# Gated cross-attention block with a shared and top-two routed expert feed-forward

A Trainium2 kernel in raw Bass, and a series of changes to it. Each change is traced through the code, then its result is given.

`attention_pass` walks tiles of 128 tokens with one hand-synchronised stream per engine: Sync moves data, the tensor engine projects, transposes and forms scores into PSUM, and the scalar, vector and Pool engines normalise, exponentiate and split values into high and low parts. Each step works on neighbouring tiles at once, so the argument `t` enters nearly every semaphore count. `x1` and the split, normalised tokens go out through DRAM scratch to `ffn_pass`. That pass first computes the routing and turns the weights through four rotating banks of `hb` (`prep_turned`, `prep_high`, `prep_low`), then runs 17 hidden chunks per group of 512 tokens and accumulates the shared and expert outputs in `acc`. Within each pass, ordering between engines, and between dependent vector instructions, is by explicit semaphore increments and waits.

## The inputs

The reference program's inputs, by name, type and shape:

~~~text
x: float32 [64, 64, 256]
ctx_2048: float32 [64, 64, 256]
mask_1xSxS2_ff0: float32 [1, 64, 64]
g_xattn: float32 [1]
g_ffn: float32 [1]
L0_xattn_Wq: float32 [256, 2048]
L0_xattn_bq: float32 [2048]
L0_xattn_Wk: float32 [256, 512]
L0_xattn_bk: float32 [512]
L0_xattn_Wv: float32 [256, 512]
L0_xattn_bv: float32 [512]
L0_xattn_Wo: float32 [2048, 256]
L0_xattn_qn_w: float32 [128]
L0_xattn_kn_w: float32 [128]
L0_ffn_gate_w: float32 [8, 256]
L0_ffn_expert_fc1: float32 [8, 176, 256]
L0_ffn_expert_fc2: float32 [8, 176, 256]
L0_ffn_expert_proj: float32 [8, 256, 176]
L0_ffn_shared_fc1: float32 [704, 256]
L0_ffn_shared_fc2: float32 [704, 256]
L0_ffn_shared_proj: float32 [256, 704]
L0_ffn_shared_gate_w: float32 [1, 256]
~~~

## The kernel

This version passes the check below. Parts that the changes do not touch are left out, as marked.

~~~python
from contextlib import ExitStack
import numpy as np
import concourse.bass as bass
from concourse import mybir
F32 = mybir.dt.float32
F32R = mybir.dt.float32r
F16 = mybir.dt.float16
BF16 = mybir.dt.bfloat16
ACT = mybir.ActivationFunctionType
ALU = mybir.AluOpType
AX = mybir.AxisListType
P = 128
C = 256
KC = C // P
HD = 128
NH = 16
NKV = 4
GQ = NH // NKV
SEQ = 64
BANK = 512
Q8 = 8
QF = NH * HD
KVF = NKV * HD
LN_EPS = 1e-5
RMS_EPS = 1e-6
QK_GAIN = 8192.0
NE = 8
F_SHARED = 704
F_MOE = 176
SH_CHUNKS = -(-F_SHARED // P)
EX_CHUNKS = NE * F_MOE // P
CHUNKS = SH_CHUNKS + EX_CHUNKS
SH_TAIL = F_SHARED - (SH_CHUNKS - 1) * P
GROUP = 512
GT = GROUP // P
def wait_for(eng, sem, value):
    if not isinstance(value, int) or value > 0:
        eng.wait_ge(sem, value)
def three_products(eng, out, stat_hi, stat_lo, mov_hi, mov_lo, first, last):
    eng.matmul(out, stat_hi, mov_hi, start=first, stop=False)
    eng.matmul(out, stat_hi, mov_lo, start=False, stop=False)
    return eng.matmul(out, stat_lo, mov_hi, start=False, stop=last)
def expert_spans(chunk):
    spans, at = [], chunk * P
    while at < (chunk + 1) * P:
        end = min((at // F_MOE + 1) * F_MOE, (chunk + 1) * P)
        spans.append((at // F_MOE, at - chunk * P, end - chunk * P))
        at = end
    return spans
def attention_pass(nc, ins, kept, scratch):
    x_tok = ins["x"].rearrange("b s c -> (b s) c")
    ctx_tok = ins["ctx"].rearrange("b s c -> (b s) c")
    T = x_tok.shape[0] // P
    x1_dram, x2h_dram, x2l_dram = scratch["x1"], scratch["x2h"], scratch["x2l"]
    ident, logits = kept["ident"], kept["logits"]
    with ExitStack() as es:
        def sb(name, shape, dt=F32):
            return es.enter_context(nc.sbuf_tensor(name, shape, dt))
        def sem(name):
            return es.enter_context(nc.semaphore(name))
# ... lines 61 to 64 left out
        mask = sb("mask", [P, SEQ])
        gate_rows = sb("gate_rows", [NE + 1, C])
        gate_t = sb("gate_t", [P, KC, NE + 1])
        norm_rows = sb("norm_rows", [P, 2, HD])
        norm_cols = sb("norm_cols", [P, 2])
# ... lines 70 to 83 left out
        sumsq = sb("sumsq", [P, NH + NKV])
        meansq = sb("meansq", [P, NH + NKV])
        rnorm = sb("rnorm", [P, NH + NKV])
        v32 = sb("v32", [P, KVF])
        v_own = sb("v_own", [P, 2, 2, KVF], F32R)
        v_other = sb("v_other", [P, 2, 2, KVF], F32R)
        qt_h, qt_l = sb("qt_h", [P, NH, P], F16), sb("qt_l", [P, NH, P], F16)
        kt_h, kt_l = sb("kt_h", [P, NKV, P], F16), sb("kt_l", [P, NKV, P], F16)
        probs = sb("probs", [P, NH, SEQ])
        row_max = sb("row_max", [P, NH])
        row_sum = sb("row_sum", [P, NH])
        row_inv = sb("row_inv", [P, NH])
        pt_h, pt_l = sb("pt_h", [P, 2, GQ, P], F32R), sb("pt_l", [P, 2, GQ, P], F32R)
        ot_h, ot_l = sb("ot_h", [P, NH, P], F32R), sb("ot_l", [P, NH, P], F32R)
        x1 = sb("x1", [P, 2, C])
        stats2 = sb("stats2", [P, 6])
        moments2 = sb("moments2", [P, 2])
        rstd2 = sb("rstd2", [P, 2])
        spacer = sb("spacer", [P, 2])
        xn2 = sb("xn2", [P, C])
        x2t = sb("x2t", [P, KC, P])
        x2_h, x2_l = sb("x2_h", [P, 2, KC, P], F32R), sb("x2_l", [P, 2, KC, P], F32R)
        tanh_g = kept["tanh_g"]
        work = es.enter_context(nc.psum_tensor("work", [P, 5, BANK], F32))
        turn = es.enter_context(nc.psum_tensor("turn", [P, 2, BANK], F32))
        yb = es.enter_context(nc.psum_tensor("yb", [P, BANK], F32))
        consts_in = sem("consts_in")
        bias_in = sem("bias_in")
        raw_in = [sem(f"raw_in{i}") for i in range(2)]
        raw_h = sem("raw_h")
        raw_l = sem("raw_l")
        ident_zero, ident_done = sem("ident_zero"), sem("ident_done")
        pool_consts = sem("pool_consts")
        w_step = sem("w_step")
        gates_done = sem("gates_done")
        gate_turned, gate_split = sem("gate_turned"), sem("gate_split")
        x_in = [sem(f"x_in{i}") for i in range(2)]
        xr_in = [sem(f"xr_in{i}") for i in range(2)]
        x_stats, x_moments, x_vareps, x_rstd = sem("x_stats"), sem("x_moments"), sem("x_vareps"), sem("x_rstd")
        xn_ready, x_turned, x_high, x_split = sem("xn_ready"), sem("x_turned"), sem("x_high"), sem("x_split")
        proj_done = sem("proj_done")
# ... lines 125 to 136 left out
        y_done, x1_ready = sem("y_done"), sem("x1_ready")
        x2_stats, x2_moments, x2_vareps, x2_rstd = (
            sem("x2_stats"), sem("x2_moments"), sem("x2_vareps"), sem("x2_rstd"))
        xn2_ready, x2_turned, x2_copied, x2_high, x2_split = (
            sem("xn2_ready"), sem("x2_turned"), sem("x2_copied"), sem("x2_high"), sem("x2_split"))
# ... lines 142 to 144 left out
        stage = [qk[:, 0:QF], es.enter_context(nc.sbuf_tensor("stage", [P, QF], F32))[:, :]]
# ... lines 146 to 163 left out
        for n, piece in enumerate(pieces):
            s = stage_of[n]
            before = raw_count[s][-1][1] if raw_count[s] else 0
            raw_count[s].append((n, before + 16 * len(piece[3])))
        raw_ready = {n: (s, c) for s in range(2) for n, c in raw_count[s]}
        WO_FIRST = 3
        def at(k, p, ahead):
            q = p + ahead
            return k + q // 2, q % 2
        def turns(step):
            def run(eng):
# ... lines 175 to 182 left out
        def has(t, ahead):
            return not isinstance(t, int) or 0 <= t + ahead < T
        block = es.enter_context(nc.Block())
        @block.sync
        def _(sp):
            def load_tile(k, p, t):
                rows = bass.ds(t * P, P)
                sp.dma_start(xt[:, p, :], x_tok[rows, :]).then_inc(x_in[p], 16)
                sp.dma_start(ct[:, p, :], ctx_tok[rows, :]).then_inc(x_in[p], 16)
            def load_piece(n):
                s = stage_of[n]
                earlier = [m for m in range(n) if stage_of[m] == s]
                if earlier:
                    sp.wait_ge(raw_l, earlier[-1] + 1)
                for part, src in pieces[n][3]:
                    sp.dma_start(part(stage[s]), src).then_inc(raw_in[s], 16)
            load_tile(0, 0, 0)
            load_piece(0)
            load_piece(1)
            sp.dma_start(mask[0:SEQ, :], ins["mask"][0, :, :]).then_inc(consts_in, 16)
            sp.dma_start(mask[SEQ:P, :], ins["mask"][0, :, :]).then_inc(consts_in, 16)
            for n, w in enumerate((ins["qn"], ins["kn"])):
                sp.dma_start(norm_rows[:, n, :], w.partition_broadcast(P)).then_inc(consts_in, 16)
                sp.dma_start(norm_cols[:, n:n + 1], w.rearrange("(p a) -> p a", a=1)).then_inc(consts_in, 16)
            sp.dma_start(gate_rows[0:NE, :], ins["gate_w"]).then_inc(consts_in, 16)
            sp.dma_start(gate_rows[NE:NE + 1, :], ins["shared_gate_w"]).then_inc(consts_in, 16)
            for n, g in enumerate((ins["g_xattn"], ins["g_ffn"])):
                sp.dma_start(kept["gates"][:, n:n + 1], g.partition_broadcast(P)).then_inc(consts_in, 16)
            at_col = 0
            for b in (ins["bq"], ins["bk"], ins["bv"]):
                n = b.shape[0]
                sp.dma_start(bias[:, at_col:at_col + n], b.partition_broadcast(P)).then_inc(bias_in, 16)
                at_col += n
            load_tile(0, 1, 1)
            for n in range(2, len(pieces)):
                load_piece(n)
            def step(k, p, t):
                if has(t, 2):
                    wait_for(sp, xn_ready, t + 1)
                    wait_for(sp, x_turned, t + 1)
                    load_tile(*at(k, p, 2), t + 2)
                if has(t, 0):
                    wait_for(sp, x1_ready, t - 1)
                    sp.dma_start(xr[:, p, :], x_tok[bass.ds(t * P, P), :]).then_inc(xr_in[p], 16)
                    wait_for(sp, v_split, t + 1)
                    wait_for(sp, pv_done, t * 4 - 4)
                    half = P // 2
                    sp.dma_start(v_other[0:half, p, :, :].bitcast(F32), v_own[half:P, p, :, :].bitcast(F32)).then_inc(v_swapped[p], 16)
                    sp.dma_start(v_other[half:P, p, :, :].bitcast(F32), v_own[0:half, p, :, :].bitcast(F32)).then_inc(v_swapped[p], 16)
                if has(t, -1):
                    pk, pp = at(k, p, -1)
                    cols = bass.ds(t * P - P, P)
                    sp.wait_ge(x1_ready, t)
                    sp.wait_ge(x2_split, t)
                    sp.dma_start(x1_dram[cols, :], x1[:, pp, :]).then_inc(x1_out[pp], 16)
                    sp.dma_start(x2h_dram[:, :, cols].rearrange("k p n -> p k n"),
                                 x2_h[:, pp, :, :].bitcast(F32)).then_inc(x2_out[pp], 16)
                    sp.dma_start(x2l_dram[:, :, cols].rearrange("k p n -> p k n"),
                                 x2_l[:, pp, :, :].bitcast(F32)).then_inc(x2_out[pp], 16)
            turns(step)(sp)
            for p in range(2):
                sp.wait_ge(x1_out[p], 16 * T // 2)
                sp.wait_ge(x2_out[p], 32 * T // 2)
# ... lines 246 to 285 left out
            def step(k, p, t):
                if has(t, -1):
                    shift(t - 1, 0)
                    shift(t - 1, 1)
                if has(t, 1):
                    reciprocal_std(t + 1)
                if has(t, 0):
                    rms_norm(t, 0)
                if has(t, -1):
                    normalise_probs(t - 1, 0)
                if has(t, 0):
                    rms_norm(t, 1)
                if has(t, -1):
                    normalise_probs(t - 1, 1)
                if has(t, 0):
                    for j in range(2, 5):
                        rms_norm(t, j)
                    pool.wait_ge(v_high, t + 1)
                    pool.tensor_tensor(v_own[:, p, 1, :], v32[:, :], v_own[:, p, 0, :],
                                       ALU.subtract).then_inc(v_split, 1)
                if has(t, -1):
                    pool.wait_ge(x2_moments, t)
                    wait_for(pool, xn2_ready, t - 1)
                    pool.tensor_tensor(rstd2[:, 0:1], moments2[:, 1:2], eps[:, 0:1], ALU.add).then_inc(x2_vareps, 1)
                    pool.wait_ge(x2_vareps, t)
                    pool.tensor_tensor(rstd2[:, 1:2], rstd2[:, 0:1], neg_half[:, 0:1], ALU.pow
                                       ).then_inc(x2_rstd, 1)
            turns(step)(pool)
        @block.scalar
        def _(act):
            act.wait_ge(consts_in, 16 * 10)
            act.activation(tanh_g[:, :], kept["gates"][:, :], ACT.Tanh).then_inc(gates_done, 1)
            def split_high(n):
                s, count = raw_ready[n]
                view, high, low, _ = pieces[n]
                act.wait_ge(raw_in[s], count)
                act.activation(high, view(stage[s]), ACT.Copy).then_inc(raw_h, 1)
            def x_highs(t):
                act.wait_ge(x_turned, t + 1)
                wait_for(act, proj_done, t * 6)
                act.activation(xc_h[:, :, :, :], turn_x, ACT.Copy).then_inc(x_high, 1)
# ... lines 327 to 335 left out
            def exponents(t, u):
                heads = slice(u * Q8, u * Q8 + Q8)
                act.wait_ge(shifted, t * 2 + (u + 1))
                act.activation(probs[:, heads, :], probs[:, heads, :], ACT.Exp).then_inc(expd, 1)
# ... lines 340 to 342 left out
            x_highs(0)
            for n in range(2, len(pieces)):
                split_high(n)
            act.wait_ge(gate_turned, 1)
            act.activation(gate_t[:, :, :], yb[:, 0:KC * (NE + 1)].rearrange("p (k n) -> p k n", k=KC),
                           ACT.Copy).then_inc(gate_split, 1)
            turn_x = turn[:, 0, :].rearrange("p (s k n) -> p s k n", s=2, k=KC)
            def step(k, p, t):
                if has(t, 0):
                    squares(t, 0)
                if has(t, -1):
                    exponents(t - 1, 0)
                if has(t, 0):
                    squares(t, 1)
                    squares(t, 2)
                if has(t, -1):
                    exponents(t - 1, 1)
                if has(t, -2):
                    act.wait_ge(lg_done, t - 1)
                    act.activation(logits[:, bass.ds(t - 2, 1), :], yb[:, 0:NE + 1].unsqueeze(1), ACT.Copy
                                   ).then_inc(lg_taken, 1)
                if has(t, 0):
                    squares(t, 3)
                    squares(t, 4)
                if has(t, 1):
                    x_highs(t + 1)
                if has(t, 0):
                    act.wait_ge(proj_taken, t * 6 + 6)
                    wait_for(act, pv_done, t * 4 - 4)
                    act.activation(v_own[:, p, 0, :], v32[:, :], ACT.Copy).then_inc(v_high, 1)
                if has(t, -1):
                    for u in range(2):
                        act.wait_ge(p_turned, t * 2 + (u - 1))
                        wait_for(act, pv_done, t * 4 - 4)
                        act.activation(pt_h[:, u, :, :], turn[:, 1 - u, :].rearrange("p (i n) -> p i n", i=GQ),
                                       ACT.Copy).then_inc(p_high, 1)
                    for g in range(NKV):
                        act.wait_ge(pv_done, t * 4 + (g - 3))
                        wait_for(act, y_done, t - 1)
                        act.activation(ot_h[:, GQ * g:GQ * g + GQ, :],
                                       work[:, 1 + g, :].rearrange("p (i n) -> p i n", i=GQ),
                                       ACT.Copy).then_inc(o_high, 1)
                if has(t, 0):
                    act.wait_ge(qk_turned, t * 5 + 1)
                    wait_for(act, s_done, t * 2)
                    act.activation(kt_h[:, :, :], turn[:, 1, :].rearrange("p (h n) -> p h n", h=NKV),
                                   ACT.Copy, scale=w_small[:, 7:8]).then_inc(qk_high, 1)
                    for j in range(4):
                        act.wait_ge(qk_turned, t * 5 + (j + 2))
                        act.activation(qt_h[:, 4 * j:4 * j + 4, :],
                                       turn[:, j % 2, :].rearrange("p (h n) -> p h n", h=4),
                                       ACT.Copy).then_inc(qk_high, 1)
                if has(t, -1):
                    pk, pp = at(k, p, -1)
                    act.wait_ge(x2_turned, t)
                    wait_for(act, lg_done, t - 1)
                    turned = yb[:, C:2 * C].rearrange("p (k n) -> p k n", k=KC)
                    act.activation(x2t[:, :, :], turned, ACT.Copy).then_inc(x2_copied, 1)
                    wait_for(act, x2_out[pp], pk * 32)
                    act.activation(x2_h[:, pp, :, :], turned, ACT.Copy).then_inc(x2_high, 1)
            turns(step)(act)
        @block.vector
        def _(dve):
            def split_low(n):
                s, _ = raw_ready[n]
                view, high, low, _ = pieces[n]
                dve.wait_ge(raw_h, n + 1)
                dve.tensor_tensor(low, view(stage[s]), high, ALU.subtract).then_inc(raw_l, 1)
            def x_statistics(k, p, t):
                dve.wait_ge(x_in[p], k * 32 + 32)
                wait_for(dve, x_moments, t)
                dve.bn_stats(stats[:, :], xt[:, p, :]).then_inc(x_stats, 1)
                wait_for(dve, xn_ready, t)
                dve.wait_ge(x_stats, t * 2 + 1)
                dve.memset(spacer[:, 0:1], 0.0).then_inc(x_stats, 1)
                dve.bn_aggr(moments[:, :], stats[:, :]).then_inc(x_moments, 1)
            def x_normalise(k, p, t):
                dve.wait_ge(x_rstd, t + 1)
                wait_for(dve, x_turned, t)
                dve.tensor_scalar(xn[:, :], xt[:, p, :], moments[:, 0:1], rstd[:, 1:2],
                                  ALU.subtract, ALU.mult).then_inc(xn_ready, 1)
            def x_lows(t, bank):
                dve.wait_ge(x_high, t + 1)
                dve.tensor_tensor(xc_l[:, :, :, :], turn[:, bank, :].rearrange("p (s k n) -> p s k n", s=2, k=KC),
                                  xc_h[:, :, :, :], ALU.subtract).then_inc(x_split, 1)
            def add_bias(t, j):
                dve.wait_ge(proj_done, t * 6 + (j + 1))
                if j == 0:
                    wait_for(dve, qk_turned, t * 5)
                if j == 5:
                    wait_for(dve, v_split, t)
                col = QF if j == 0 else QF + KVF if j == 5 else (j - 1) * BANK
                dst = v32[:, :] if j == 5 else qk[:, col:col + BANK]
                dve.tensor_tensor(dst, work[:, j % 5, :], bias[:, col:col + BANK], ALU.add
                                  ).then_inc(proj_taken, 1)
# ... lines 438 to 471 left out
            dve.reciprocal(w_small[:, 5:6], w_small[:, 4:5]).then_inc(w_step, 1)
            dve.tensor_scalar(w_small[:, 6:7], w_small[:, 4:5], float(np.float32(1.0) / np.sqrt(np.float32(HD))),
                              HD / QK_GAIN ** 2, ALU.mult, ALU.mult).then_inc(w_step, 1)
            dve.wait_ge(w_step, 8)
# ... lines 476 to 479 left out
            dve.wait_ge(bias_in, 48)
            for n in range(2, len(pieces)):
                split_low(n)
            dve.wait_ge(w_step, 9)
            dve.wait_ge(gates_done, 1)
            def step(k, p, t):
# ... lines 486 to 507 left out
                if has(t, -1):
                    for u in range(2):
                        dve.wait_ge(p_high, t * 2 + (u - 1))
                        dve.tensor_tensor(pt_l[:, u, :, :], turn[:, 1 - u, :].rearrange("p (i n) -> p i n", i=GQ),
                                          pt_h[:, u, :, :], ALU.subtract).then_inc(p_split, 1)
                    for g in range(NKV):
                        heads = slice(GQ * g, GQ * g + GQ)
                        dve.wait_ge(o_high, t * 4 + (g - 3))
                        dve.tensor_tensor(ot_l[:, heads, :], work[:, 1 + g, :].rearrange("p (i n) -> p i n", i=GQ),
                                          ot_h[:, heads, :], ALU.subtract).then_inc(o_split, 1)
                    dve.wait_ge(y_done, t)
                    dve.wait_ge(xr_in[pp], pk * 16 + 16)
                    wait_for(dve, x1_out[pp], pk * 16)
                    dve.scalar_tensor_tensor(x1[:, pp, :], yb[:, 0:C], tanh_g[:, 0:1], xr[:, pp, :],
                                             ALU.mult, ALU.add).then_inc(x1_ready, 1)
                    dve.wait_ge(x1_ready, t)
                    wait_for(dve, x2_moments, t - 1)
                    dve.bn_stats(stats2[:, :], x1[:, pp, :]).then_inc(x2_stats, 1)
                    wait_for(dve, xn2_ready, t - 1)
                    dve.wait_ge(x2_stats, t * 2 - 1)
                    dve.memset(spacer[:, 1:2], 0.0).then_inc(x2_stats, 1)
                    dve.bn_aggr(moments2[:, :], stats2[:, :]).then_inc(x2_moments, 1)
                if has(t, 0):
                    dve.wait_ge(qk_high, t * 5 + 1)
                    dve.scalar_tensor_tensor(kt_l[:, :, :], turn[:, 1, :].rearrange("p (h n) -> p h n", h=NKV),
                                             w_small[:, 7:8], kt_h[:, :, :], ALU.mult, ALU.subtract
                                             ).then_inc(qk_split, 1)
                for j in range(4):
                    if j == 2 and has(t, -1):
                        dve.wait_ge(x2_rstd, t)
                        wait_for(dve, x2_turned, t - 1)
                        dve.tensor_scalar(xn2[:, :], x1[:, pp, :], moments2[:, 0:1], rstd2[:, 1:2],
                                          ALU.subtract, ALU.mult).then_inc(xn2_ready, 1)
                    if has(t, 0):
                        dve.wait_ge(qk_high, t * 5 + (j + 2))
                        dve.tensor_tensor(qt_l[:, 4 * j:4 * j + 4, :],
                                          turn[:, j % 2, :].rearrange("p (h n) -> p h n", h=4),
                                          qt_h[:, 4 * j:4 * j + 4, :], ALU.subtract).then_inc(qk_split, 1)
                if has(t, 0):
# ... lines 547 to 554 left out
        def _(pe):
# ... lines 556 to 562 left out
            def project(t, j):
                if j in (0, 1, 2):
                    wait_for(pe, s_taken, t * 4 - 2 if j < 2 else t * 4)
                if j == 0:
                    pe.wait_ge(x_split, t + 1)
                if j == 4:
                    wait_for(pe, o_split, t * 4 - 4)
                if j == 5:
                    pe.wait_ge(proj_taken, t * 6 + 1)
                if isinstance(t, int) and t == 0:
                    pe.wait_ge(raw_l, 1 if j in (0, 5) else WO_FIRST)
                src = 1 if j in (0, 5) else 0
                w_h, w_l = (wkv_h, wkv_l) if j in (0, 5) else (wq_h, wq_l)
                col = {0: 0, 5: KVF}.get(j, (j - 1) * BANK)
                for kc in range(KC):
# ... lines 578 to 581 left out
            def turn_heads(j):
                col = QF if j == 0 else (j - 1) * BANK
                bank = 1 if j == 0 else (j - 1) % 2
                for i in range(4):
                    ins_ = pe.transpose(turn[:, bank, i * P:i * P + P], qk[:, col + i * HD:col + (i + 1) * HD],
                                        ident[:, :])
                ins_.then_inc(qk_turned, 1)
# ... lines 589 to 595 left out
            def weighted_values(p, g):
# ... lines 597 to 599 left out
                for b in range(2):
                    v = v_own if b == slot else v_other
                    cols = slice(b * SEQ, b * SEQ + SEQ)
                    ins_ = three_products(
# ... lines 604 to 613 left out
            def step(k, p, t):
# ... lines 615 to 628 left out
                if has(t, -1):
# ... lines 630 to 647 left out
                    if isinstance(t, int) and t == 1:
                        pe.wait_ge(raw_l, len(pieces))
                        pe.wait_ge(gate_split, 1)
                    wait_for(pe, lg_taken, t - 1)
# ... lines 652 to 687 left out
def ffn_pass(nc, ins, kept, scratch, out):
    T = kept["logits"].shape[1]
    NG = T // GT
# ... lines 691 to 693 left out
    with ExitStack() as es:
        def sb(name, shape, dt=F32):
            return es.enter_context(nc.sbuf_tensor(name, shape, dt))
        def sem(name):
            return es.enter_context(nc.semaphore(name))
        w12_h, w12_l = sb("w12_h", [P, CHUNKS, 2 * KC, P], F32R), sb("w12_l", [P, CHUNKS, 2 * KC, P], F32R)
        wp_h, wp_l = sb("wp_h", [P, CHUNKS, C], F32R), sb("wp_l", [P, CHUNKS, C], F32R)
        RAW = 4
# ... lines 702 to 717 left out
        hb = es.enter_context(nc.psum_tensor("hb", [P, 4, BANK], F32))
        acc = es.enter_context(nc.psum_tensor("acc", [P, 4, BANK], F32))
# ... lines 720 to 742 left out
        def rows_of(c):
            return SH_TAIL if c == SH_CHUNKS - 1 else P
        def prep_views(n, high_or_low):
            kind, c = prep[n]
            bank = hb[:, n % 4, :]
            if kind == "fc":
                dst = (w12_h, w12_l)[high_or_low]
                r = rows_of(c)
                return [(bank.rearrange("p (m f) -> p m f", m=2 * KC)[:, :, 0:r], dst[:, c, :, 0:r])]
            dst = (wp_h, wp_l)[high_or_low]
            return [(bank[0:rows_of(m), i * C:(i + 1) * C], dst[0:rows_of(m), m, :]) for i, m in enumerate(c)]
        def steps(step):
            def run(eng):
                step(0, 0, 0)
                step(0, 1, 1)
                with eng.Fori(1, NG // 2) as k:
                    step(k, 0, k * 2)
                    step(k, 1, k * 2 + 1)
                step(NG // 2, 0, NG)
            return run
        def has(n, ahead):
            return not isinstance(n, int) or 0 <= n + ahead < NG
        block = es.enter_context(nc.Block())
        @block.sync
        def _(sp):
            def load_fc(c):
                slot = c % RAW
                if c >= RAW:
                    sp.wait_ge(prep_turned, fill_of_fc[c - RAW] + 1)
                shared, r0 = c < SH_CHUNKS, (c if c < SH_CHUNKS else c - SH_CHUNKS) * P
                for f, w in enumerate(fc_rows[0 if shared else 1]):
                    sp.dma_start(raw_fc[0:rows_of(c), slot, f, :], w[r0:r0 + rows_of(c), :]
                                 ).then_inc(fc_in[slot], 16)
# ... lines 776 to 780 left out
            def load_residual(p, n):
                sp.dma_start(xy[:, p, :, :], x1_dram[bass.ds(n * GROUP, GROUP), :].rearrange(
                    "(j p) c -> p j c", p=P)).then_inc(xy_in[p], 16)
# ... lines 784 to 792 left out
            for kc in range(KC):
                sp.dma_start(raw_ep[:, kc, :].rearrange("p (e f) -> p e f", e=NE),
                             ins["expert_proj"][:, kc * P:(kc + 1) * P, :].rearrange("e p f -> p e f")
                             ).then_inc(proj_in, 16)
# ... lines 797 to 805 left out
            def step(k, p, n, more):
                q = 1 - p
                if has(n, 0) and more:
                    wait_for(sp, h2_done, n * CHUNKS)
                    load_tokens(q, n + 1)
                    if isinstance(n, int) and n == 0:
                        sp.wait_ge(prep_turned, len(prep))
                    wait_for(sp, weighed, n * EX_CHUNKS)
                    load_weights_of_tokens(q, n + 1)
                if has(n, -1):
                    before = k - 1 if p == 0 else k
                    sp.wait_ge(ex_taken, n * GT)
                    sp.dma_start(out_tok[bass.ds(n * GROUP - GROUP, GROUP), :].rearrange("(j p) c -> p j c", p=P),
                                 xy[:, q, :, :]).then_inc(y_out[q], 16)
                    sp.wait_ge(y_out[q], before * 16 + 16)
                if has(n, 0) and more:
                    load_residual(q, n + 1)
            step(0, 0, 0, True)
            step(0, 1, 1, True)
            with sp.Fori(1, NG // 2 - 1) as k:
                step(k, 0, k * 2, True)
                step(k, 1, k * 2 + 1, True)
            step(NG // 2 - 1, 0, NG - 2, True)
            step(NG // 2 - 1, 1, NG - 1, False)
            step(NG // 2, 0, NG, False)
        @block.gpsimd
        def _(pool):
            def step(k, p, n):
                if not has(n, 0):
                    return
                pool.wait_ge(wt_in[p], (k * 16 + 16) * sum(len(expert_spans(cc)) for cc in range(EX_CHUNKS)))
                for cc in range(EX_CHUNKS):
                    c = SH_CHUNKS + cc
                    par = (p + c) % 2
                    pool.wait_ge(silu_done, n * CHUNKS + (c + 1))
                    pool.tensor_tensor(act_s[:, par, :], act_s[:, par, :], weight[:, p, cc, :], ALU.mult
                                       ).then_inc(weighed, 1)
            steps(step)(pool)
        @block.scalar
        def _(act):
            act.wait_ge(route, 2)
            act.activation(prob[:, :, :], prob[:, :, :], ACT.Exp).then_inc(route_exp, 1)
            act.activation(col["sig"][:, :].unsqueeze(2), logits[:, :, NE:NE + 1], ACT.Exp, scale=-1.0
                           ).then_inc(gate_exp, 1)
            for n in range(len(prep)):
                act.wait_ge(prep_turned, n + 1)
                for src, dst in prep_views(n, 0):
                    ins_ = act.activation(dst, src, ACT.Copy)
                ins_.then_inc(prep_high, 1)
            def step(k, p, n):
                for c in range(CHUNKS):
                    m = n * CHUNKS + c
                    par = (p + c) % 2
                    if has(n, 0):
                        act.wait_ge(h1_done, m + 1)
                        wait_for(act, h_done, m - 1)
                        act.activation(act_s[:, par, :], hb[:, 2 * par, :], ACT.Silu).then_inc(silu_done, 1)
                    if has(n, 0) and (c > 0 or has(n, -1)) or (c == 0 and has(n, -1)):
                        act.wait_ge(h_done, m)
                        wait_for(act, down_done, m - 2)
                        act.activation(hid_h[:, 1 - par, :], hid[:, 1 - par, :], ACT.Copy).then_inc(hid_high, 1)
            steps(step)(act)
        @block.vector
        def _(dve):
            c = SH_CHUNKS - 1
            for w in (w12_h, w12_l):
                dve.memset(w[:, c, :, SH_TAIL:P].bitcast(F32), 0.0).then_inc(zeroed, 1)
            for w in (wp_h, wp_l):
                dve.memset(w[SH_TAIL:P, c, :].bitcast(F32), 0.0).then_inc(zeroed, 1)
            for e in range(NE):
                dve.memset(kept["rank"][:, e:e + 1], float(NE - e)).then_inc(desc_ready, 1)
            chain = 0
            def link(ins_):
                nonlocal chain
                chain += 1
                ins_.then_inc(route, 1)
                dve.wait_ge(route, chain)
            wide = lambda t: t[:, :].unsqueeze(2).broadcast_to([P, T, NE])
            rank = kept["rank"][:, :].unsqueeze(1).broadcast_to([P, T, NE])
            expert_logits = logits[:, :, 0:NE]
            link(dve.tensor_reduce(col["max"][:, :], expert_logits, AX.X, ALU.max))
            link(dve.tensor_tensor(prob[:, :, :], expert_logits, wide(col["max"]), ALU.subtract))
            dve.wait_ge(route_exp, 1)
            link(dve.tensor_reduce(col["sum"][:, :], prob[:, :, :], AX.X, ALU.add))
            link(dve.reciprocal(col["inv"][:, :], col["sum"][:, :]))
            link(dve.tensor_tensor(prob[:, :, :], prob[:, :, :], wide(col["inv"]), ALU.mult))
            dve.wait_ge(desc_ready, NE)
            for pick, left in ((pick1, prob), (pick2, comb)):
                link(dve.tensor_reduce(col["top"][:, :], left[:, :, :], AX.X, ALU.max))
                link(dve.tensor_tensor(hit[:, :, :], left[:, :, :], wide(col["top"]), ALU.is_equal))
                link(dve.tensor_tensor(hit[:, :, :], hit[:, :, :], rank, ALU.mult))
                link(dve.tensor_reduce(col["place"][:, :], hit[:, :, :], AX.X, ALU.max))
                link(dve.tensor_tensor(pick[:, :, :], hit[:, :, :], wide(col["place"]), ALU.is_equal))
# ... lines 899 to 906 left out
            link(dve.tensor_scalar(sgate[:, :], col["sig"][:, :], tanh_g[:, 1:2], None, ALU.mult))
            for n in range(len(prep)):
                dve.wait_ge(prep_high, n + 1)
                for (src, low), (_, high) in zip(prep_views(n, 1), prep_views(n, 0)):
                    ins_ = dve.tensor_tensor(low, src, high, ALU.subtract)
                ins_.then_inc(prep_low, 1)
            dve.wait_ge(comb_turned, 1)
            dve.tensor_copy(comb_t[:, :, :], hb[:, COMB_BANK, 0:T * NE].rearrange("p (h n) -> p h n", n=P)
                            ).then_inc(comb_copied, 1)
            def step(k, p, n):
                for c in range(CHUNKS):
                    m = n * CHUNKS + c
                    par = (p + c) % 2
                    if has(n, 0):
                        dve.wait_ge(h2_done, m + 1)
                        if c < SH_CHUNKS:
                            dve.wait_ge(silu_done, m + 1)
                        else:
                            dve.wait_ge(weighed, n * EX_CHUNKS + (c - SH_CHUNKS + 1))
                        wait_for(dve, hid_low, m - 1)
                        dve.tensor_tensor(hid[:, par, :], hb[:, 2 * par + 1, :], act_s[:, par, :], ALU.mult
                                          ).then_inc(h_done, 1)
                    if has(n, 0) and (c > 0 or has(n, -1)) or (c == 0 and has(n, -1)):
                        dve.wait_ge(hid_high, m)
                        dve.tensor_tensor(hid_l[:, 1 - par, :], hid[:, 1 - par, :], hid_h[:, 1 - par, :],
                                          ALU.subtract).then_inc(hid_low, 1)
                    if c == 3 and has(n, -1):
                        dve.wait_ge(down_done, n * CHUNKS)
                        for j in range(GT):
                            dve.scalar_tensor_tensor(
                                xy[:, 1 - p, j, :], acc[:, 2 + j // 2, (j % 2) * C:(j % 2 + 1) * C],
                                tanh_g[:, 1:2], xy[:, 1 - p, j, :], ALU.mult, ALU.add).then_inc(ex_taken, 1)
                    if c == SH_CHUNKS + 3 and has(n, 0):
                        dve.wait_ge(down_done, n * CHUNKS + SH_CHUNKS)
                        dve.wait_ge(xy_in[p], k * 16 + 16)
                        for j in range(GT):
                            dve.scalar_tensor_tensor(
                                xy[:, p, j, :], acc[:, j // 2, (j % 2) * C:(j % 2 + 1) * C],
                                sgate[:, bass.ds(n * GT + j, 1)], xy[:, p, j, :], ALU.mult, ALU.add
                            ).then_inc(sh_taken, 1)
            steps(step)(dve)
        @block.tensor
        def _(pe):
            for n, (kind, c) in enumerate(prep):
                if n >= 4:
                    pe.wait_ge(prep_low, n - 3)
                if kind == "fc":
                    pe.wait_ge(fc_in[c % RAW], (c // RAW + 1) * 32)
                    r = rows_of(c)
                    for m in range(2 * KC):
                        ins_ = pe.transpose(hb[:, n % 4, m * P:m * P + r],
                                            raw_fc[0:r, c % RAW, m // KC, (m % KC) * P:(m % KC + 1) * P],
                                            ident[0:r, 0:r])
                else:
                    pe.wait_ge(proj_in, 48)
                    for i, m in enumerate(c):
                        raw, f0 = (raw_sp, m * P) if m < SH_CHUNKS else (raw_ep, (m - SH_CHUNKS) * P)
                        r = rows_of(m)
                        for kc in range(KC):
                            at_ = i * C + kc * P
                            ins_ = pe.transpose(hb[0:r, n % 4, at_:at_ + P], raw[:, kc, f0:f0 + r], ident[:, :])
                ins_.then_inc(prep_turned, 1)
            pe.wait_ge(route, ROUTE_COMB)
            pe.wait_ge(prep_low, (len(prep) - 1) // 4 * 4 + 1)
            for h in range(T * NE // P):
                per = P // NE
                ins_ = pe.transpose(hb[:, COMB_BANK, h * P:(h + 1) * P],
                                    comb[:, h * per:(h + 1) * per, :].rearrange("p t e -> p (t e)"), ident[:, :])
            ins_.then_inc(comb_turned, 1)
            pe.wait_ge(prep_low, len(prep))
            pe.wait_ge(comb_copied, 1)
            pe.wait_ge(zeroed, 4)
            def up(k, p, n, c):
                m = n * CHUNKS + c
                par = (p + c) % 2
                if c == 0:
                    pe.wait_ge(xg_in[p], k * 32 + 32)
                wait_for(pe, h_done, m - 1)
                for f, done in enumerate((h1_done, h2_done)):
                    for kc in range(KC):
                        ins_ = three_products(pe, hb[:, 2 * par + f, :], w12_h[:, c, f * KC + kc, :],
                                              w12_l[:, c, f * KC + kc, :], xg_h[:, p, kc, :], xg_l[:, p, kc, :],
                                              kc == 0, kc == KC - 1)
                    ins_.then_inc(done, 1)
            def down(n, c, par):
                pe.wait_ge(hid_low, n * CHUNKS + (c + 1))
                if c == 0:
                    wait_for(pe, sh_taken, n * GT)
                if c == SH_CHUNKS:
                    wait_for(pe, ex_taken, n * GT)
                base = 0 if c < SH_CHUNKS else 2
                last = c in (SH_CHUNKS - 1, CHUNKS - 1)
                for j in range(GT):
                    dst = acc[:, base + j // 2, (j % 2) * C:(j % 2 + 1) * C]
                    cols = slice(j * P, (j + 1) * P)
                    opens = c in (0, SH_CHUNKS) and j % 2 == 0
                    pe.matmul(dst, hid_h[:, par, cols], wp_h[:, c, :], start=opens, stop=False,
                              skip_group_check=True)
                    pe.matmul(dst, hid_h[:, par, cols], wp_l[:, c, :], start=False, stop=False,
                              skip_group_check=True)
                    ins_ = pe.matmul(dst, hid_l[:, par, cols], wp_h[:, c, :], start=False, stop=last,
                                     skip_group_check=True)
                ins_.then_inc(down_done, 1)
            def step(k, p, n):
                for c in range(CHUNKS):
                    if has(n, 0):
                        up(k, p, n, c)
                    if c >= 2 and has(n, 0):
                        down(n, c - 2, (p + c) % 2)
                    if c < 2 and has(n, -1):
                        down(n - 1, c + CHUNKS - 2, (p + c) % 2)
            steps(step)(pe)
ROUTE_COMB = 18
COMB_BANK = 0
def flamingo_block(nc, x, ctx_2048, mask, g_xattn, g_ffn, Wq, bq, Wk, bk, Wv, bv, Wo, qn_w, kn_w, gate_w,
                   expert_fc1, expert_fc2, expert_proj, shared_fc1, shared_fc2, shared_proj, shared_gate_w, out):
    B, S, _ = x.shape
    N = B * S
# ... lines 1025 to 1028 left out
    scratch = dict(
        x1=nc.dram_tensor("x1_scratch", [N, C], F32, kind="Internal").ap(),
        x2h=nc.dram_tensor("x2h_scratch", [KC, P, N], F32, kind="Internal").ap(),
        x2l=nc.dram_tensor("x2l_scratch", [KC, P, N], F32, kind="Internal").ap(),
        comb=nc.dram_tensor("comb_scratch", [N // P, NE, P], F32, kind="Internal").ap(),
    )
    with ExitStack() as es:
        kept = {name: es.enter_context(nc.sbuf_tensor(name, shape, F32)) for name, shape in (
            ("ident", [P, P]), ("logits", [P, N // P, NE + 1]), ("gates", [P, 2]), ("tanh_g", [P, 2]),
            ("rank", [P, NE]))}
        attention_pass(nc, ins, kept, scratch)
        ffn_pass(nc, ins, kept, scratch, out)
_INS = ['x', 'ctx_2048', 'mask_1xSxS2_ff0', 'g_xattn', 'g_ffn', 'L0_xattn_Wq', 'L0_xattn_bq', 'L0_xattn_Wk',
        'L0_xattn_bk', 'L0_xattn_Wv', 'L0_xattn_bv', 'L0_xattn_Wo', 'L0_xattn_qn_w', 'L0_xattn_kn_w',
        'L0_ffn_gate_w', 'L0_ffn_expert_fc1', 'L0_ffn_expert_fc2', 'L0_ffn_expert_proj', 'L0_ffn_shared_fc1',
        'L0_ffn_shared_fc2', 'L0_ffn_shared_proj', 'L0_ffn_shared_gate_w']
_OUTS = [((64, 64, 256), 'float32')]
def kernel(**inputs):
# ... lines 1047 to 1052 left out
    for name in _INS:
        a = _np.ascontiguousarray(inputs[name])
        arrays[f"in_{name}_dram"] = a
        args.append(nc.dram_tensor(f"in_{name}_dram", a.shape, _mybir.dt.from_np(a.dtype), kind="ExternalInput").ap())
    for i, (shape, dtype) in enumerate(_OUTS):
        dt = _mybir.dt.from_np(_np.dtype(dtype))
        args.append(nc.dram_tensor(f"out_{i}_dram", shape, dt, kind="ExternalOutput").ap())
# ... lines 1060 to 1063 left out
~~~

## The check

Each version is built for the chip and then run in the instruction-level simulator with its race detector on. The run must end, and the outputs must be finite and agree with the reference within bounds. A version can fail by a data race (a PSUM bank conflict among them), a semaphore race, a deadlock, NaN or inf, wrong values, a read of memory that it has not written, or a refusal by the build. The simulator fills memory that was never written with NaN and refuses most reads of bytes that still belong to an earlier tile.

## Change 1, to the kernel above

~~~diff
--- before.py
+++ after.py
@@ -967,7 +967,7 @@
                             ins_ = pe.transpose(hb[0:r, n % 4, at_:at_ + P], raw[:, kc, f0:f0 + r], ident[:, :])
                 ins_.then_inc(prep_turned, 1)
             pe.wait_ge(route, ROUTE_COMB)
-            pe.wait_ge(prep_low, (len(prep) - 1) // 4 * 4 + 1)
+            pe.wait_ge(prep_low, len(prep) - 3)
             for h in range(T * NE // P):
                 per = P // NE
                 ins_ = pe.transpose(hb[:, COMB_BANK, h * P:(h + 1) * P],
~~~

The tensor engine's wait on `prep_low` before the `comb` transposes into `hb[:, COMB_BANK, ...]` now uses `len(prep) - 3` instead of `(len(prep) - 1) // 4 * 4 + 1`. Two things are to be checked: whether the new count includes the `dve` subtraction of the last `prep` entry held in bank `COMB_BANK`, and whether the `act` copy reading that same bank is ordered before those transposes.

`prep` entry `n` uses `hb[:, n % 4, :]`, and `COMB_BANK = 0`. `CHUNKS` is 17: there are 17 `fc` entries, and at two 256-column blocks to a 512-column bank the projections take nine more. That makes 26 entries, and bank 0 last holds entry 24. `dve` adds one to `prep_low` per entry, so entry 24's subtraction brings it to 25. The old expression gives 25; the new one gives 23 and covers entries 0 to 22. `pe.wait_ge(route, ROUTE_COMB)` does not help, since the `link` calls stand before the `prep` loop on `dve`.

In this stage the tensor engine learns of `act` only through `dve`, whose `dve.wait_ge(prep_high, n + 1)` precedes subtraction `n`. A count of 23 therefore proves 23 entries copied by `act`, and entry 24 is not among them. The engine's own loop asks less still: entry 25 waits for 22.

So the `comb` transposes can write bank 0 while `act` reads entry 24 from it on the same partitions. The Trainium skill (PSUM — Partial Sum Buffer) calls that a collision, which the hardware does not arbitrate.

Verdict: it fails with a data race.

Result: the version failed with a data race.

~~~text
PsumBankConflict: PSUM bank conflict (core 0): PE WRITE(hb) and the earlier Activation READ(hb) both use PSUM bank 0, partitions 0-31, and nothing orders them: the earlier instruction is Activation instruction #1258 and engine PE is only synchronized with Activation instructions through #1254. Two engines may not access one 2048-byte PSUM bank within the same 32-partition quadrant at the same time, reads included and whether or not their bytes overlap (here partitions 0-127 on Activation and 0-127 on PE): the bank is one single-ported RAM per partition and the hardware does not arbitrate. On trn2 the NEFF runs to completion and NRT reports TRAINIUM_NC_ERROR_TYPE_PSUM_COLLISION (NRT_EXEC_COMPLETED_WITH_ERR, code 1004), a colliding read can return corrupted data and a colliding Activation or DVE write is mostly dropped; measured for every pairing of a PE write, an Activation read or write and a DVE read or write in one block, clean across quadrants and across banks. Order the two with a semaphore wait, or put them on different banks. (neuron-cc's scheduler fences such pairs, in a pass concourse does not run; Tile serializes the accesses to each PSUM bank.)
[cut]
~~~

## Change 2, to the kernel above

~~~diff
--- before.py
+++ after.py
@@ -412,9 +412,9 @@
                 dve.wait_ge(x_in[p], k * 32 + 32)
                 wait_for(dve, x_moments, t)
                 dve.bn_stats(stats[:, :], xt[:, p, :]).then_inc(x_stats, 1)
+                dve.wait_ge(x_stats, t + 1)
                 wait_for(dve, xn_ready, t)
-                dve.wait_ge(x_stats, t * 2 + 1)
-                dve.memset(spacer[:, 0:1], 0.0).then_inc(x_stats, 1)
+                dve.wait_ge(x_stats, 1)
                 dve.bn_aggr(moments[:, :], stats[:, :]).then_inc(x_moments, 1)
             def x_normalise(k, p, t):
                 dve.wait_ge(x_rstd, t + 1)
~~~

In `x_statistics` the memset of `spacer` between `bn_stats` and `bn_aggr` is removed, and the `x_stats` wait becomes one for `t + 1` and one for `1`. Two things are to be checked: whether `bn_aggr` reads `stats` only after the same tile's `bn_stats` has completed, and whether `x_stats` stands at exactly `t + 1` after tile `t` in unrolled and looped steps alike.

`bn_stats` writes `stats` and raises `x_stats` by one on completion; `bn_aggr` reads `stats`. Between them now stands `dve.wait_ge(x_stats, t + 1)`. The removed memset touched only `spacer[:, 0:1]`, which nothing printed reads. The Trainium skill (VectorE: DVE Perf Modes) says that a semaphore is enough for a read after a write on this engine, so no spacing instruction is needed. `bn_aggr` also keeps `wait_for(dve, xn_ready, t)`, which keeps `moments` until the previous tile's `x_normalise` has read it.

One call of `x_statistics` now adds one to `x_stats` and one to `x_moments`. Before its `bn_stats`, the call waits for `x_moments` to reach `t`, so `t` earlier calls have finished both instructions and `x_stats` stands at `t`. The new `bn_stats` makes it `t + 1`: 1 for tile 0, 2 for tile 1.

The wait uses `t` as an integer or a loop expression, in the form that `dve.wait_ge(x_rstd, t + 1)` already has. The further wait for 1 is met by then. Count and wait agree on every tile.

Verdict: it passes the check.

Result: the version passed the check.

## Change 3, to the kernel above

~~~diff
--- before.py
+++ after.py
@@ -523,9 +523,9 @@
                     dve.wait_ge(x1_ready, t)
                     wait_for(dve, x2_moments, t - 1)
                     dve.bn_stats(stats2[:, :], x1[:, pp, :]).then_inc(x2_stats, 1)
+                    dve.wait_ge(x2_stats, t)
                     wait_for(dve, xn2_ready, t - 1)
-                    dve.wait_ge(x2_stats, t * 2 - 1)
-                    dve.memset(spacer[:, 1:2], 0.0).then_inc(x2_stats, 1)
+                    dve.wait_ge(x2_stats, 1)
                     dve.bn_aggr(moments2[:, :], stats2[:, :]).then_inc(x2_moments, 1)
                 if has(t, 0):
                     dve.wait_ge(qk_high, t * 5 + 1)
~~~

In the vector step the memset of `spacer` between `bn_stats` and `bn_aggr` on `stats2` is removed, and the `x2_stats` wait becomes one for `t` and one for `1`. Two things are to be checked: whether `x2_stats` reaches `t` only once tile `t - 1` has its `bn_stats` complete, and whether `bn_aggr` overwrites `moments2` only after the previous tile's readers have finished.

Under `has(t, -1)` the step handles tile `t - 1`, and its `bn_stats` on `stats2` is now the only instruction that raises `x2_stats`, by one. Before it, `wait_for(dve, x2_moments, t - 1)` shows that tiles 0 to `t - 2` have aggregated, so `x2_stats` stands at `t - 1`. It reaches `t` only when the new `bn_stats` completes: 1 at `t` = 1, 2 at `t` = 2. `dve.wait_ge(x2_stats, t)` holds `bn_aggr` until then, and the wait for 1 is already met. The dropped memset wrote only `spacer[:, 1:2]`, which carried no data.

`moments2` has two readers. Pool reads `moments2[:, 1:2]` into `rstd2`, waits for `x2_vareps`, then raises `x2_rstd`. The vector engine reads `moments2[:, 0:1]` to form `xn2`, after waiting for `x2_rstd`, and raises `xn2_ready`.

One count of `xn2_ready` therefore covers both reads of a tile. `wait_for(dve, xn2_ready, t - 1)` still precedes `bn_aggr`, so the readers of tile `t - 2` have finished before `moments2` is overwritten.

Verdict: it passes the check.

Result: the version passed the check.
